# A change to a kernel

A Trainium2 kernel in raw Bass. Each change is traced through the code before it is run; then its result is given, and at the end why.

## The inputs

The reference program's inputs, by name, type and shape:

~~~text
x: float32 [1, 512, 1024]
ctx_2048: float32 [1, 8192, 1024]
mask_BxSxS2_ff0: float32 [1, 512, 8192]
L0_xattn_Wq: float32 [1024, 1024]
L0_xattn_bq: float32 [1024]
L0_xattn_Wk: float32 [1024, 1024]
L0_xattn_bk: float32 [1024]
L0_xattn_Wv: float32 [1024, 1024]
L0_xattn_bv: float32 [1024]
L0_attn_Wq: float32 [1024, 1024]
L0_attn_Wk: float32 [1024, 256]
L0_attn_Wv: float32 [1024, 256]
L0_attn_Wproj: float32 [1024, 1024]
L0_attn_q_gain: float32 [16]
L0_attn_q_A: float32 [1024, 16]
L0_attn_q_B: float32 [16, 1024]
L0_attn_k_A: float32 [1024, 16]
L0_attn_k_B: float32 [16, 256]
L0_attn_v_A: float32 [1024, 16]
L0_attn_v_B: float32 [16, 256]
L0_attn_p_A: float32 [1024, 16]
L0_attn_p_B: float32 [16, 1024]
L0_ffn_router_weight: float32 [16, 1024]
L0_ffn_e_bias: float32 [16]
L0_ffn_w_up: float32 [16, 1024, 512]
L0_ffn_w_down: float32 [16, 512, 1024]
L0_ffn_shared_up: float32 [1024, 2048]
L0_ffn_shared_down: float32 [2048, 1024]
~~~

## The kernel

This version passes the check below. Parts that the changes do not touch are left out, as marked.

~~~python
from contextlib import ExitStack
import numpy as np
import concourse.bass as bass
from concourse import mybir
F32 = mybir.dt.float32
F32R = mybir.dt.float32r
I32 = mybir.dt.int32
ALU = mybir.AluOpType
ACT = mybir.ActivationFunctionType
AX = mybir.AxisListType
P = 128
T = 512
D = 1024
TB = T // P
DB = D // P
W = 512
# ... lines 17 to 67 left out
def cross_projections(nc, block, m, ins, resid, QT, K, V, raw, at, kv_loaded, ident, ln, weff, weff_stored):
# ... lines 69 to 86 left out
    with ExitStack() as stage:
# ... lines 88 to 99 left out
        bank = m.psum("a_banks", [P, 8, W], stack=stage)
# ... lines 101 to 257 left out
        def _(dve):
# ... lines 259 to 267 left out
            def xt_lo(n):
# ... lines 269 to 280 left out
            xt_lo(0)
            xt_lo(1)
            x_stats(2)
            xt_lo(2)
            ln.norm(dve, 0, resid, resid, mean_var, rstd, 2)
            xt_lo(3)
            x_stats(3)
            xt_lo(4)
            ln.norm(dve, 0, resid, resid, mean_var, rstd, 3)
            xt_lo(5)
            weights_lo(1)
            xt_lo(6)
            xt_lo(7)
            dve.wait_ge(bias_loaded, 64)
            for g in range(GROUPS):
                if 1 <= g <= 4:
                    dve.wait_ge(block_loaded, 16 * g)
                    for i in range(4):
                        n = 4 * (g - 1) + i
                        dve.wait_ge(low_ready, n + 1)
                        dve.tensor_tensor(w_block[:, i, :], w_block[:, i, :], bank[:, 4 * ((g - 1) % 2) + i, :],
                                          ALU.add).then_inc(low_done, 1)
                if g == 5:
                    dve.wait_ge(weff_stored, 64)
                if 2 * g + 2 < HALVES:
                    weights_lo(2 * g + 2)
                for o in range(4 * g, 4 * g + 4):
                    i = o % 4
                    dve.wait_ge(out_ready, o + 1)
                    if o >= 2:
                        dve.wait_ge(out_lo, o - 1)
                    psum = bank[:, 4 * (g % 2) + i, :]
                    if g < 2:
                        op = dve.tensor_tensor(tmp[:, o % 2, :], psum, bv_rows[:, g * W:(g + 1) * W], ALU.add)
                    elif g < 4:
                        op = dve.tensor_scalar(tmp[:, o % 2, :], psum, b_cols[:, o - 8:o - 7], SCALE,
                                               ALU.add, ALU.mult)
                    else:
                        op = dve.tensor_scalar(tmp[:, o % 2, :], psum, b_cols[:, o - 8:o - 7], None, ALU.add)
                    op.then_inc(biased, 1)
                    dve.wait_ge(out_hi, o + 1)
                    dve.tensor_tensor(out_tile(o, False), tmp[:, o % 2, :], f32(out_tile(o, True)),
                                      ALU.subtract).then_inc(out_lo, 1)
                if 2 * g + 3 < HALVES:
                    weights_lo(2 * g + 3)
                if g == 0:
                    dve.tensor_copy(p_hi[0:3 * RANK, :, :], p_raw[0:3 * RANK, :, :]).then_inc(low_done, 1)
                    dve.wait_ge(low_done, 1)
                    for k in range(2):
                        dve.scalar_tensor_tensor(p_s[0:3 * RANK, k, :], f32(p_hi[0:3 * RANK, k, :]),
                                                 stack_mask[0:3 * RANK, k:k + 1], p_raw[0:3 * RANK, k, :],
                                                 ALU.mult, ALU.add).then_inc(low_done, 1)
        return out_lo
H, HKV, HD = 16, 4, 64
GROUP = H // HKV
RANK = 16
RMS_EPS = float(np.finfo(np.float32).eps)
MASKED = -1e30
PAIRS = H // 2
UNITS = TB * PAIRS
PIECES = 3 * TB
CHUNKS = 16
STEPS = TB * CHUNKS
SPLITS = STEPS - TB
BODY = 2 * TB
Y_BANK, FILL_BANK = 4, 5
MINC = 10
MAXC = (2 * T - 16) // P + 16
SEQ = (3, 2, 1, 0)
ORDER = ((0, 0), (0, 1), (0, 2), (0, 3), (1, 0), (2, 0), (1, 1), (2, 1), (1, 2), (1, 3), (2, 2), (2, 3))
AHEAD = 7
FILLED = PIECES - AHEAD
TAKEN = [3 * i + 3 for i in range(FILLED)]
PIECE_SLOTS = {5: 5, 6: 9, 7: 13, 8: 19, 9: 25, 10: 31, 11: 37}
ROWS_SLOTS = {8: 28, 9: 30, 10: 40, 11: 42, 12: 55, 13: 57}
FILL_PARTS = (((0, 1), (2,)), ((3, 4), (5,)), ((6,), (7,)))
def route_rows(pe, out, F, first, last, blocks=range(DB)):
    for e in blocks:
        w, rows = F["rw_pair"][:, e, :], slice(first, last)
        pe.matmul(out[:, rows], w, F["xT_hi"][:, e, rows], start=e == 0, stop=False)
        mm = pe.matmul(out[:, rows], w, F["xT_lo"][:, e, rows], start=False, stop=e == DB - 1)
    return mm
def attention(nc, block, m, ins, resid, QT, K, V, raw, s_sb, PT, at, kv_loaded, ident, y_dram, ln, d, F, weff, weff_stored,
              own_split):
    QT_hi, QT_lo = QT
    K_hi, K_lo = K
    V_hi, V_lo = V
    PT_hi, PT_lo = PT
    names = """masked rowmax newmax stats_ready exp_done pt_ready pt_hi pt_lo pv_ready acc_done sum_done
        kv_hi kv_split recip zeros_done y_cleared scores_ready""".split()
    b = {n: m.sem("b_" + n) for n in names}
    mask_loaded = [m.sem(f"b_mask_loaded{i}") for i in range(4)]
    names = """tab_loaded consts_done causal_done ab_loaded table_hi table_split
        xt_ready xt_hi xt_lo w_hi w_split group_done lr_ready lr_hi lr_lo
        out_ready piece_copied piece_out ms_done rms_done gained normed cos_done sin_done
        rotated qk_ready qk_read v_step vss vnorm vn_done
        s_ready s_masked s_max s_exp pt_ready pt_act pt_dve y_ready recip_done y_done
        yv dot along y_out add_done""".split()
    s = {n: m.sem("c_" + n) for n in names}
    with ExitStack() as stage:
        sb = lambda *a: m.sb(*a, stack=stage)
        neg_rowmax = sb("b_neg_rowmax", [P, 2])
        neg_max = sb("b_neg_max", [P, 2, TB])
        change = sb("b_change", [P, TB])
        alpha = sb("b_alpha", [P, TB])
        rowsum = sb("b_rowsum", [P, TB])
        total = sb("b_total", [P, TB])
        stats, mean_var = sb("c_stats", [P, TB, 2, 6]), sb("c_mean_var", [P, TB, 2])
        rstd, consts = sb("c_rstd", [P, TB]), sb("c_consts", [P, 3])
        cos, sin = sb("c_cos", [P, TB, HD // 2]), sb("c_sin", [P, TB, HD // 2])
        gain, causal = sb("c_gain", [P, H]), sb("c_causal", [P, P])
        stack_mask = sb("c_stack_mask", [P, 5])
        vss, ms = sb("c_vss", [P, TB * HKV]), sb("c_ms", [P, 3, 8])
        s_neg_max, s_rowsum, recip = sb("c_neg_max", [P, 2, 2]), sb("c_rowsum", [P, 2, 2]), sb("c_recip", [P, 4, 2])
        dots = sb("c_dots", [P, 2, GROUP])
        bank = F["bank"]
        S_ps, T_ps = bank[:, 0:2, :], bank[:, 2:4, :]
        zeros = at("c_zeros", [P, D], F32, "lr")
        lr_s, lr_lo = at("c_lr_s", [P, T], F32R, "lr"), at("c_lr_lo", [P, T], F32R, "lr", 2048)
        qT, y = at("c_qT", [P, PAIRS, T], F32, "QT_hi"), at("c_y", [P, TB, D], F32, "QT_lo")
        A_raw, A_hi, A_lo = (at("c_A_raw", [P, DB, P], F32, "QT_hi"), at("c_A_hi", [P, DB, P], F32R, "QT_hi", 4096),
                             at("c_A_lo", [P, DB, P], F32R, "QT_hi", 8192))
        B_raw = at("c_B_raw", [P, 3, W], F32, "QT_hi", 12288)
        B = at("c_B", [P, 3, 2, W], F32R, "QT_lo", 4096)
        B_m, B_s = B[:, :, 0, :], B[:, :, 1, :]
        kT = at("c_kT", [P, HKV, T], F32, "V_hi1")
        lr_hi = at("c_lr_hi", [P, T], F32R, "V_hi1")
        v_sb, vn = at("c_v", [P, TB, HKV * HD], F32, "V_hi1", 8192), at("c_vn", [P, TB, HKV * HD], F32, "V_hi1", 12288)
        key_piece, piece = at("c_key_piece", [P, TB, W], F32, "s_sb"), at("c_piece", [P, 3, W], F32, "V_lo1")
        sq, cosp = at("c_sq", [P, 2, W], F32, "V_lo1", 6144), at("c_cosp", [P, 2, W], F32, "V_lo1", 10240)
        along = at("c_along", [P, 2, GROUP * HD], F32, "V_lo1", 14336)
        p_sb, pT_sb = at("c_probs", [P, 2, 2, W], F32, "s_sb"), at("c_PT", [P, 2, 2, W], F32, "PT")
        v_sq = at("c_v_sq", [P, TB * HKV * HD], F32, "PT")
        xT_hi, xT_lo = (x[:, 0, :, :].rearrange("p b n -> p (b n)").rearrange("p (e t) -> p e t", t=T)
                        for x in (V_hi, V_lo))
        blocks = lambda ap: ap.rearrange("p (e t) -> p e t", t=P)
        def O_ps(u):
            return bank[:, 4 + 2 * (u % 2):6 + 2 * (u % 2), :].rearrange("p h n -> p (h n)")
        def split_tile(hi, u):
            par, q = (u // TB + 1) % 2, u % TB
            k, v = (K_hi, V_hi) if hi else (K_lo, V_lo)
            if q < 2:
                return k[:, par, 4 * q:4 * q + 4, :]
            return v[:, par, 2 * (q - 2):2 * (q - 2) + 2, :]
        def raw_tile(u):
            n = W if u % TB < 2 else D
            return raw[:, u % 2, :].rearrange("p (b n) -> p b n", n=n)
        def x_row(t):
            return raw[:, t // 2, (t % 2) * D:(t % 2 + 1) * D]
        def raw_loaded(eng, i, turn):
            eng.wait_ge(kv_loaded[i], 16 * (SPLITS // 2 + turn + 1))
        def w_piece(x, w):
            return x[:, (w // 2) % 2, 4 * (w % 2):4 * (w % 2) + 4, :]
        def w_raw(w):
            return raw[:, w % 2, :].rearrange("p (e n) -> p e n", n=W)
        def xt_tile(x, n):
            t, h = divmod(n % (2 * TB), 2)
            if n >= 2 * TB:
                t = SEQ[t]
            return x[:, 4 * h:4 * h + 4, t * P:(t + 1) * P]
        def xn_bank(n):
            return bank[:, (2, 3, 6, 7)[n % 4], :]
        def out_bank(o):
            return bank[:, 1 if o == 2 * TB - 2 else FILL_BANK, :]
        def xt_bank(n):
            if n < 2 * TB:
                return bank[:, n % 2, :]
            return bank[:, 0 if n == 4 * TB - 1 else Y_BANK, :]
        def heads(i):
            return HKV if i < TB else 8
        def tile_of(i):
            g, t = ORDER[i]
            return SEQ[t] if g else t
        def last_of(t):
            return ORDER.index((2, t))
        def piece_row(i):
            return key_piece[:, i, :] if i < TB else piece[:, (i - TB) % 3, :]
        def by_heads(row, i):
            return row[:, 0:heads(i) * HD].rearrange("p (h d) -> p h d", d=HD)
        def half(row, i, k):
            return by_heads(row, i)[:, :, k * 32:(k + 1) * 32]
        def piece_bank(i):
            return bank[:, (2, 3, 4, 5, 7, 6, 4)[i] if i < AHEAD else FILL_BANK, :]
        def turn_bank(i):
            return bank[:, i % 2 if i < 5 else Y_BANK, :]
        def keys_of(u):
            return (SEQ[u // PAIRS] + 1) * P
        def s_banks(u):
            return bank[:, 2:4, :] if u % 2 == 0 else bank[:, 6:8, :]
        def slot_read(eng, k):
            for j, at_slot in PIECE_SLOTS.items():
                if at_slot == k:
                    eng.wait_ge(s["qk_read"], j + 1)
                    return True
            for n, at_slot in ROWS_SLOTS.items():
                if at_slot == k:
                    eng.wait_ge(s["xt_lo"], n + 1)
                    return True
            return False
        def passes(engine, step, after):
            for u in range(BODY):
                step(0, u, u)
            with engine.Fori(1, STEPS // BODY - 1) as it:
                for u in range(BODY):
                    step(it * BODY, u, BODY)
            last = STEPS - BODY
            for u in range(BODY):
                step(last, u, last + u)
            after(STEPS)
        @block.sync
        def _(sp):
            def load(base, u):
                sp.wait_ge(b["kv_split"], base + (u - 1))
                sp.dma_start(raw[:, u % 2, :], ins["kv"][base + u]).then_inc(kv_loaded[u % 2], 16)
            with sp.Fori(1, SPLITS // 2) as it:
                for u in range(2):
                    load(it * 2, u)
            def load_weights(w):
                if w == 6:
                    sp.wait_ge(weff_stored, 64)
                sp.dma_start(raw[:, w % 2, :], ins["attn_w"][w] if w < 6 else weff[w - 6]
                             ).then_inc(kv_loaded[w % 2], 16)
            sp.wait_ge(b["kv_split"], SPLITS)
            load_weights(0)
            load_weights(1)
            for i in range(2):
                sp.wait_ge(s["w_split"], i + 1)
                sp.dma_start(raw[:, i, :].rearrange("p (t d) -> p t d", d=D),
                             ins["x"][2 * i:2 * i + 2].rearrange("t p d -> p t d")).then_inc(kv_loaded[i], 16)
            sp.wait_ge(b["scores_ready"], STEPS)
            sp.dma_start(A_raw[:, :, :], ins["attn_A"]).then_inc(s["ab_loaded"], 16)
            sp.dma_start(B_raw[:, :, :], ins["attn_B"]).then_inc(s["ab_loaded"], 16)
            sp.wait_ge(s["xt_ready"], TB)
            load_weights(2)
            sp.wait_ge(s["xt_ready"], 2 * TB)
            load_weights(3)
            for w in range(4, 10):
                sp.wait_ge(s["w_split"], w - 1)
                load_weights(w)
            sp.wait_ge(s["qk_ready"], PIECES)
            for i in range(2):
                sp.dma_start(F["s_raw"][:, i, :], ins["shared_w"][i]).then_inc(d[f"s_loaded{i}"], 16)
        @block.gpsimd
        def _(pool):
            for u in range(4):
                pool.wait_ge(own_split, 8 if u < 2 else 21 + u)
                pool.dma_start(s_sb[:, u, :], ins["mask"][u]).then_inc(mask_loaded[u], 16)
            pool.memset(zeros[:, :], 0.0).then_inc(b["zeros_done"], 1)
            pool.dma_start(cos[:, :, :], ins["cos"]).then_inc(s["tab_loaded"], 16)
            pool.dma_start(sin[:, :, :], ins["sin"]).then_inc(s["tab_loaded"], 16)
            pool.dma_start(gain[:, :], ins["gain"].to_broadcast([P, H])).then_inc(s["tab_loaded"], 16)
            pool.dma_start(stack_mask[:, :], ins["stack_mask"]).then_inc(s["tab_loaded"], 16)
            for i, c in enumerate((LN_EPS, -0.5, 0.5)):
                pool.memset(consts[:, i:i + 1], c).then_inc(s["consts_done"], 1)
# ... lines 535 to 581 left out
            def tables():
                pool.wait_ge(s["piece_out"], PIECES)
                pool.wait_ge(s["qk_ready"], PIECES)
# ... lines 585 to 626 left out
        def _(pe):
# ... lines 628 to 649 left out
            def values(base, u, known):
                par, qb = (u // TB) % 2, u % TB
                pe.wait_ge(b["pt_lo"], base + (u + 1))
                if known >= TB and qb == 0:
                    pe.wait_ge(b["kv_split"], base + u)
                if known >= 2:
                    pe.wait_ge(b["acc_done"], base + (u - 1))
                for k in range(4):
                    for h in range(2):
                        mm = matmul_3pass(bank[:, 4 + 2 * (u % 2) + h, :],
                                          PT_hi[:, u % 2, k * P:(k + 1) * P],
                                          PT_lo[:, u % 2, k * P:(k + 1) * P],
                                          V_hi[:, par, k, h * W:(h + 1) * W],
                                          V_lo[:, par, k, h * W:(h + 1) * W],
                                          first=k == 0, last=k == 3)(pe)
                mm.then_inc(b["pv_ready"], 1)
            def step(base, u, known):
# ... lines 667 to 669 left out
                if known >= 2:
                    values(base, u - 2, known - 2)
            def turn_x(t):
                for h in range(2):
                    n = 2 * t + h
                    pe.wait_ge(ln.xn_done, TB + t + 1)
                    if n >= 2:
                        pe.wait_ge(s["xt_lo"], n - 1)
# ... lines 678 to 684 left out
            def after(n):
                transpose(0, n - 1, n - 1)
                values(0, n - 2, n - 2)
                turn_x(0)
                values(0, n - 1, n - 1)
# ... lines 690 to 699 left out
            def low_rank():
                pe.wait_ge(s["table_split"], 1)
                pe.wait_ge(s["xt_lo"], 2 * TB)
# ... lines 703 to 718 left out
            def turn_piece(i):
                pe.wait_ge(s["rotated"], i + 1)
                if 2 <= i < 5:
                    pe.wait_ge(s["qk_read"], i - 1)
                if i == 5:
                    pe.wait_ge(s["piece_copied"], AHEAD)
                for k in range(4):
                    mm = pe.transpose(turn_bank(i)[:, k * P:(k + 1) * P],
                                      piece_row(i)[:, k * P:(k + 1) * P], ident[:, :])
                mm.then_inc(s["qk_ready"], 1)
            pe.wait_ge(s["xt_lo"], 2)
# ... lines 730 to 732 left out
            pe.wait_ge(s["xt_lo"], 4)
            project(0, 1, 0, DB, piece_bank(1))
            turn_x(3)
            pe.wait_ge(s["xt_lo"], 6)
# ... lines 737 to 745 left out
            project_low(5)
            turn_piece(0)
            turn_piece(1)
            pe.wait_ge(s["piece_copied"], 3)
            project(1, SEQ[1], 0, DB, piece_bank(6))
            project_low(6)
            turn_piece(2)
            turn_piece(3)
            turn_piece(4)
            def heads_scores(u):
                qb, p = divmod(u, PAIRS)
                n = keys_of(u)
                if u >= 2:
                    pe.wait_ge(s["s_exp"], u - 1)
                if u == 1:
                    pe.wait_ge(s["piece_copied"], 6)
                if u % PAIRS in (0, 4):
                    pe.wait_ge(s["qk_read"], ORDER.index((1 + p // 4, qb)) + 1)
                for h in range(2):
                    rows = slice(HD * h, HD * h + HD)
                    mm = pe.matmul(s_banks(u)[:, h, 0:n], qT[rows, p, SEQ[qb] * P:(SEQ[qb] + 1) * P],
                                   kT[rows, 2 * p // GROUP, 0:n], start=True, stop=True)
                mm.then_inc(s["s_ready"], 1)
            def heads_transpose(u):
                pe.wait_ge(s["s_exp"], u + 1)
                if u >= 1:
                    pe.wait_ge(s["pt_act"], u)
                    pe.wait_ge(s["pt_dve"], u)
                else:
                    pe.wait_ge(s["qk_read"], 5)
                for h in range(2):
                    for k in range(keys_of(u) // P):
                        mm = pe.transpose(bank[:, h, k * P:(k + 1) * P],
                                          p_sb[:, u % 2, h, k * P:(k + 1) * P], ident[:, :])
                mm.then_inc(s["pt_ready"], 1)
            def heads_values(u):
                g = 2 * (u % PAIRS) // GROUP
                pe.wait_ge(s["pt_act"], u + 1)
                pe.wait_ge(s["pt_dve"], u + 1)
                if u == 0:
                    pe.wait_ge(s["piece_copied"], AHEAD)
                k = 2 * (u + 2)
                if not slot_read(pe, k) and not slot_read(pe, k - 1) and u >= 1:
                    pe.wait_ge(s["y_done"], u)
                keys = keys_of(u) // P
                for h in range(2):
                    for k in range(keys):
                        mm = pe.matmul(bank[:, Y_BANK, h * HD:(h + 1) * HD],
                                       pT_sb[:, u % 2, h, k * P:(k + 1) * P], v_sb[:, k, g * HD:(g + 1) * HD],
                                       start=k == 0, stop=k == keys - 1)
                mm.then_inc(s["y_ready"], 1)
            def turn_y(n):
                t, h = divmod(n - 2 * TB, 2)
                pe.wait_ge(s["y_out"], HKV * (t + 1))
                for i in range(4):
                    e = 4 * h + i
                    mm = pe.transpose(xt_bank(n)[:, i * P:(i + 1) * P], y[:, t, e * P:(e + 1) * P], ident[:, :])
                mm.then_inc(s["xt_ready"], 1)
            def slot(k):
                if k not in PIECE_SLOTS.values() and k not in ROWS_SLOTS.values():
                    return
                step = k // 2
                if k % 2 or not slot_read(pe, k - 1):
                    if step - 1 - (k % 2 == 0) >= 1:
                        pe.wait_ge(s["y_done"], step - 1 - (k % 2 == 0))
                for i, at_slot in PIECE_SLOTS.items():
                    if at_slot == k:
                        turn_piece(i)
                for n, at_slot in ROWS_SLOTS.items():
                    if at_slot == k:
                        turn_y(n)
            def fill(st, part):
                n, third = divmod(st if st < 3 * FILLED else st - 1, 3)
                if st == 3 * FILLED:
                    return
                blocks_of = FILL_PARTS[third][part]
                for e in blocks_of:
                    if n >= FILLED:
                        output(n - FILLED, e, e + 1)
                        continue
                    i = AHEAD + n
                    g, t = ORDER[i]
                    if e == 0:
                        pe.wait_ge(s["piece_copied"], i if n else TB)
                    mm = project(g, tile_of(i), e, e + 1, bank[:, FILL_BANK, :])
                    if e == DB - 1:
                        if t == TB - 1:
                            mm.then_inc(s["group_done"], 1)
                        project_low(i)
            def output(o, first, last):
                t, c = divmod(o, 2)
                for e in range(first, last):
                    if e % 4 == 0:
                        pe.wait_ge(s["xt_lo"], 2 * TB + 2 * t + e // 4 + 1)
                    if e == 0:
                        pe.wait_ge(s["add_done"], min(o, 2 * TB - 2)) if o else pe.wait_ge(s["piece_copied"], PIECES)
                    mm = project(3 + c, SEQ[t], e, e + 1, out_bank(o))
                if last == DB:
                    mm.then_inc(s["out_ready"], 1)
            for st in range(UNITS + 2):
                slot(2 * st)
                if st < UNITS:
                    heads_scores(st)
                if 1 <= st <= UNITS:
                    heads_transpose(st - 1)
                if st >= 2:
                    heads_values(st - 2)
                fill(st, 0)
                slot(2 * st + 1)
                fill(st, 1)
            def turn_xn(t):
                pe.wait_ge(ln.xn_done, 2 * TB + t + 1)
                for h in range(2):
                    n = 2 * t + h
                    if n >= 4:
                        pe.wait_ge(d["xt_lo_done"], n - 3)
                    for i in range(4):
                        e = 4 * h + i
                        mm = pe.transpose(xn_bank(n)[:, i * P:(i + 1) * P], F["xn"][:, SEQ[t], e * P:(e + 1) * P],
                                          ident[:, :])
                    mm.then_inc(d["xt_ready"], 1)
            turn_xn(0)
            pe.wait_ge(s["y_done"], UNITS)
            turn_y(4 * TB - 2)
            turn_y(4 * TB - 1)
            turn_xn(1)
            output(6, 0, DB)
            output(7, 0, DB)
            turn_xn(2)
            pe.wait_ge(d["xt_lo_done"], 4)
            pe.wait_ge(d["rw_split"], 1)
            route_rows(pe, bank[:, Y_BANK, :], F, 2 * P, T, range(4))
            turn_xn(3)
            route_rows(pe, bank[:, Y_BANK, :], F, 2 * P, T, range(4, DB))
        @block.scalar
        def _(act):
# ... lines 882 to 940 left out
            def square_piece(i):
# ... lines 942 to 946 left out
                elif i:
# ... lines 948 to 956 left out
            def turned_piece(i):
# ... lines 958 to 960 left out
                act.activation(dst, blocks(turn_bank(i)), ACT.Copy).then_inc(s["qk_read"], 1)
            def pt_act(u):
                n = keys_of(u)
# ... lines 964 to 967 left out
            def exps(u):
                n = keys_of(u)
# ... lines 970 to 1001 left out
            def slot(k):
                for i, at_slot in PIECE_SLOTS.items():
                    if at_slot == k:
                        turned_piece(i)
                for n, at_slot in ROWS_SLOTS.items():
                    if at_slot == k:
# ... lines 1008 to 1027 left out
            def shared_hi(i):
                act.wait_ge(d[f"s_loaded{i}"], 16)
                act.wait_ge(s["out_ready"], PIECES + 2 * TB - 1)
# ... lines 1031 to 1046 left out
        def _(dve):
# ... lines 1048 to 1139 left out
            def xt_lo(n):
                dve.wait_ge(s["xt_hi"], n + 1)
                dve.tensor_tensor(xt_tile(xT_lo, n), blocks(xt_bank(n)), f32(xt_tile(xT_hi, n)),
                                  ALU.subtract).then_inc(s["xt_lo"], 1)
# ... lines 1144 to 1187 left out
            def maxima(u):
                n = keys_of(u)
# ... lines 1190 to 1197 left out
            def pt_dve(u):
                n = keys_of(u)
# ... lines 1200 to 1206 left out
            def take_y(u):
# ... lines 1208 to 1210 left out
                dve.tensor_tensor(y[:, qb, p * P:(p + 1) * P].rearrange("p (h d) -> p h d", d=HD),
                                  bank[:, Y_BANK, 0:P].rearrange("p (h d) -> p h d", d=HD),
# ... lines 1213 to 1224 left out
            def add_out(o):
                t, c = divmod(o, 2)
                t = SEQ[t]
                dve.wait_ge(s["out_ready"], PIECES + o + 1)
                dve.tensor_tensor(resid[:, t, c * W:(c + 1) * W], resid[:, t, c * W:(c + 1) * W],
                                  out_bank(o), ALU.add).then_inc(s["add_done"], 1)
            def half_stats(t, h):
                dve.wait_ge(s["add_done"], 2 * t + h + 1)
# ... lines 1233 to 1247 left out
            xt_lo(0)
            xt_lo(1)
# ... lines 1250 to 1253 left out
            xt_lo(2)
            xt_lo(3)
# ... lines 1256 to 1258 left out
            for n in range(4, 8):
                xt_lo(n)
# ... lines 1261 to 1284 left out
            def slot(k):
                for n, at_slot in ROWS_SLOTS.items():
                    if at_slot == k:
                        xt_lo(n)
# ... lines 1289 to 1328 left out
            xt_lo(4 * TB - 2)
            xt_lo(4 * TB - 1)
# ... lines 1331 to 1369 left out
def ffn_semaphores(m):
    names = """s_loaded0 s_loaded1 s_hi s_split unit_ready unit_relu unit_square unit_hi unit_lo unit_added
# ... lines 1372 to 1375 left out
        rows_read add_done out_stored""".split()
# ... lines 1377 to 1401 left out
def ffn(nc, block, m, ins, resid, ident, xn_dram, y_dram, ln, out, s, F):
    rows_loaded = [m.sem(f"d_rows{t}") for t in range(TB)]
    with ExitStack() as stage:
# ... lines 1405 to 1434 left out
        bank = F["bank"]
        H_BANK, A_BANK, X_BANK, Y_BANK, LOGIT_BANK = 2, 3, 4, 6, 4
        lgt = bank[:, 7, :].rearrange("p (t n) -> p t n", n=P)
        before = bank[:, 6, 0:TB * E].rearrange("p (t e) -> p t e", e=E)
# ... lines 1439 to 1448 left out
        def shared_piece_free(eng, i, before_last=None):
            if i == 6:
                eng.wait_ge(s["logits_ready"], 1)
            elif 12 <= i < 16:
                eng.wait_ge(s["unit_ready"], i - 11)
            elif 16 <= i < 20:
                eng.wait_ge(s["unit_ready"], 24)
            elif 20 <= i < 24:
                eng.wait_ge(s["unit_ready"], 24 + i - 19)
            elif 24 <= i < 28:
                eng.wait_ge(s["unit_ready"], 36)
            elif i >= 28:
# ... lines 1461 to 1465 left out
        def unit_bank_free(eng, n):
            if n >= 4 and n not in (42, 43):
# ... lines 1468 to 1470 left out
                else:
                    eng.wait_ge(s["unit_added"], downs_before(b + 1))
# ... lines 1473 to 1592 left out
        def _(pe):
# ... lines 1594 to 1652 left out
            def down(c, k, first):
# ... lines 1654 to 1656 left out
                for f in range(4):
                    pe.wait_ge(s["e_split"], k + f + 1)
                    for h in range(2):
                        cols = slice(h * W, (h + 1) * W)
                        mm = matmul_3pass(bank[:, Y_BANK + h, :], eaT_hi[:, f, :], eaT_lo[:, f, :],
# ... lines 1662 to 1695 left out
            pe.wait_ge(s["unit_added"], 8)
# ... lines 1697 to 1747 left out
        def _(act):
# ... lines 1749 to 1790 left out
            def y(c, k_end):
# ... lines 1792 to 1794 left out
                act.activation(wide(y_sb[:, :]), bank[:, Y_BANK:Y_BANK + 2, :], ACT.Copy).then_inc(s["y_done"], 1)
# ... lines 1796 to 1845 left out
                    shared_hi(20)
                for j in range(4):
                    expert_hi(12 + 8 * c + j, 4 + 2 * c, j, 4)
                    if c == 4 and j == 1:
                        load_shared(22)
                if c == 3:
                    unit(24)
                    load_shared(19)
                if c == 4:
                    shared_hi(21)
                    unit(27)
                    load_shared(23)
                    shared_hi(22)
                y(c, 12 + 8 * c)
                if c == 3:
                    shared_hi(18)
                for j in range(4):
                    expert_hi(16 + 8 * c + j, 5 + 2 * c, j, 0)
                    if c == 2 and j == 1:
                        shared_hi(16)
                if c == 3:
                    unit(25)
                    shared_hi(19)
                    load_shared(20)
                    unit(26)
                if c == 4:
                    shared_hi(23)
                if c == 6:
                    shared_hi(24)
                    shared_hi(25)
            last = last_chunk(act)
            with act.Fori(STATIC, last - 1) as c:
                a_hi(c)
                relu(c + 1, c * 8 + 8)
                rows_hi(c + 2)
                for j in range(4):
                    expert_hi(c * 8 + (12 + j), c * 2 + 4, j, 4)
                y(c, c * 8 + 12)
                for j in range(4):
                    expert_hi(c * 8 + (16 + j), c * 2 + 5, j, 0)
            prev = chunk_before_last(act)
            unit(36)
            shared_hi(26)
            a_hi(prev)
            relu(last, prev * 8 + 8)
            for j in range(4):
                expert_hi(prev * 8 + (12 + j), prev * 2 + 4, j, 4)
            shared_hi(27)
            unit(37)
            y(prev, prev * 8 + 12)
            a_hi(last)
            shared_hi(28, prev)
            unit(38)
            shared_hi(29, prev)
            y(last, last * 8 + 8)
            shared_hi(30, prev)
            unit(39)
            shared_hi(31, prev)
            for t in range(TB - 1):
                act.wait_ge(s["add_done"], t + 1)
                act.dma_start(out[t], resid[:, t, :]).then_inc(s["out_stored"], 16)
            for c in range(2):
                act.wait_ge(s["unit_added"], 31 + c)
                act.wait_ge(s["add_done"], TB)
                act.dma_start(out[TB - 1][:, c * W:(c + 1) * W],
                              resid[:, TB - 1, c * W:(c + 1) * W]).then_inc(s["out_stored"], 16)
            act.wait_ge(s["out_stored"], 16 * (TB + 1))
        @block.vector
        def _(dve):
            steps = [0]
            def step(op):
                steps[0] += 1
                op.then_inc(s["route"], 1)
                dve.wait_ge(s["route"], steps[0])
            def shared_lo(i):
                hi, lo = shared_place(i)
                dve.wait_ge(s["s_hi"], i + 1)
                dve.tensor_tensor(lo, s_raw[:, i % 2, :], f32(hi), ALU.subtract).then_inc(s["s_split"], 1)
            def unit_lo(n):
                o, i = up_index(n), n % UNITS_A_GROUP
                if o >= UP_UNITS:
                    dve.wait_ge(s["unit_square"], o - UP_UNITS + 1)
                dve.wait_ge(s["unit_hi"], o + 1)
                square = F["a_first"][:, i, :] if o < UP_UNITS else a_u[:, :]
                dve.tensor_tensor(aT_lo[:, i, :], square, f32(aT_hi[:, i, :]),
                                  ALU.subtract).then_inc(s["unit_lo"], 1)
            def add_unit(n):
                t, c = divmod(n % UNITS_A_GROUP - UP_UNITS, 2)
                dve.wait_ge(s["unit_ready"], n + 1)
                if n >= UNITS_A_GROUP:
                    dve.wait_ge(s["unit_added"], downs_before(n) - 7)
                dst = resid[:, t, c * W:(c + 1) * W]
                dve.tensor_tensor(dst, dst, unit_bank(n), ALU.add).then_inc(s["unit_added"], 1)
            def expert_lo(k, j, first):
                dve.wait_ge(s["e_hi"], k + 1)
                dve.tensor_tensor(e_lo[:, first + j, :], e_raw[:, j, :], f32(e_hi[:, first + j, :]),
                                  ALU.subtract).then_inc(s["e_split"], 1)
            def rows_lo(c):
                for h in range(2):
                    dve.wait_ge(s["tx_hi"], c * 2 + h + 1)
                    part = slice(4 * h, 4 * h + 4)
                    dve.tensor_tensor(xgT_lo[:, part, :], blocks(bank[:, X_BANK + h, :]),
                                      f32(xgT_hi[:, part, :]), ALU.subtract).then_inc(s["tx_lo"], 1)
            def a_lo(c):
                dve.wait_ge(s["ta_hi"], c + 1)
                dve.tensor_tensor(eaT_lo[:, :, :], blocks(bank[:, A_BANK, :]), f32(eaT_hi[:, :, :]),
                                  ALU.subtract).then_inc(s["ta_lo"], 1)
            def first_of_max(out, x, top, key, rank, shape):
                whole = top.unsqueeze(2).to_broadcast(shape)
                step(dve.tensor_reduce(top, x, AX.X, ALU.max))
                step(dve.tensor_tensor(key, x, whole, ALU.is_equal))
                step(dve.tensor_tensor(key, key, rank, ALU.mult))
                step(dve.tensor_reduce(top, key, AX.X, ALU.max))
                step(dve.tensor_tensor(out, key, whole, ALU.is_equal))
            by_group = lambda x: x.rearrange("p t (g k) -> p (t g) k", k=GSZ)
            flat = lambda x: x.rearrange("p t g -> p (t g)")
            gshape, sshape, eshape = [P, TB * EG, GSZ], [P, TB, EG], [P, TB, E]
            srank = rank[:, E - EG:E].unsqueeze(1).to_broadcast(sshape)
            erank = rank[:, :].unsqueeze(1).to_broadcast(eshape)
            G = {n: x[:, :, :] for n, x in (("max", gmax), ("score", gscore), ("left", gleft), ("key", gkey),
                                            ("pick", gpick), ("mask", gmask))}
            def route_scores():
                dve.wait_ge(s["lg_read"], 2)
# ... lines 1969 to 2059 left out
            add_unit(4)
            add_unit(5)
            route_slots()
            add_unit(6)
            add_unit(7)
            route_lanes()
            shared_lo(8)
            add_unit(8)
            add_unit(9)
            route_tokens()
            shared_lo(9)
            add_unit(10)
            shared_lo(10)
            add_unit(11)
# ... lines 2074 to 2091 left out
            add_unit(16)
            add_unit(17)
            for j in range(4):
                expert_lo(8 + j, j, 0)
            for c in range(STATIC):
# ... lines 2097 to 2102 left out
                for j in range(4):
                    expert_lo(12 + 8 * c + j, j, 4)
                    if c == 5 and j == 1:
                        add_unit(28)
                        add_unit(29)
                    if c == 6 and j == 1:
                        add_unit(32)
                        add_unit(33)
                if c < 3:
                    add_unit(18 + 2 * c)
                if c == 3:
                    unit_lo(24)
                    shared_lo(18)
                if c == 4:
                    shared_lo(21)
                    unit_lo(27)
                    shared_lo(22)
                for j in range(4):
                    expert_lo(16 + 8 * c + j, j, 0)
                    if c == 2 and j == 1:
                        shared_lo(16)
                if c < 3:
                    add_unit(19 + 2 * c)
                if c == 3:
                    unit_lo(25)
                    shared_lo(19)
                    unit_lo(26)
                if c == 4:
                    shared_lo(23)
                if c == 5:
                    add_unit(30)
                    add_unit(31)
                if c == 6:
                    add_unit(34)
                    add_unit(35)
                    shared_lo(24)
                    shared_lo(25)
            last = last_chunk(dve)
            with dve.Fori(STATIC, last - 1) as c:
                a_lo(c)
                rows_lo(c + 2)
                for j in range(4):
                    expert_lo(c * 8 + (12 + j), j, 4)
                for j in range(4):
                    expert_lo(c * 8 + (16 + j), j, 0)
            shared_lo(26)
            unit_lo(36)
            a_lo(chunk_before_last(dve))
            for j in range(4):
                expert_lo(last * 8 + (4 + j), j, 4)
            shared_lo(27)
            unit_lo(37)
            a_lo(last)
            shared_lo(28)
            unit_lo(38)
            shared_lo(29)
            shared_lo(30)
            unit_lo(39)
            shared_lo(31)
            def add_rows(t):
                dve.wait_ge(rows_loaded[t], 16 * TOPK)
                for k in range(TOPK):
                    i = TOPK * t + k
                    if k:
                        dve.wait_ge(s["rows_read"], t + 1)
                    else:
                        dve.wait_ge(s["unit_added"], 24 + 2 * min(t + 1, TB - 1))
                    op = dve.scalar_tensor_tensor(resid[:, t, :], rows[i], weights[:, k, t:t + 1],
                                                  resid[:, t, :], ALU.mult, ALU.add)
                    op.then_inc(s["rows_read"] if k == 0 else s["add_done"], 1)
            for n in range(40, 43):
                add_unit(n)
            add_rows(0)
            add_unit(43)
            add_rows(1)
            add_unit(44)
            add_unit(45)
            add_rows(2)
            add_rows(3)
            dve.wait_ge(s["add_done"], TB)
            for n in range(46, 48):
                add_unit(n)
def build(nc, ins, out):
    xn_dram = nc.dram_tensor("xn_dram", (T, D), F32, kind="Internal").ap()
    weff = nc.dram_tensor("weff_dram", (4, P, 4 * W), F32, kind="Internal").ap()
    y_dram = nc.dram_tensor("y_dram", (MAXC * P, D), F32, kind="Internal").ap()
    with ExitStack() as stack:
        m = Memory(nc, stack)
        resid = m.sb("resid", [P, TB, D])
        ident = m.sb("ident", [P, P])
        ln = LayerNorm(m)
        with ExitStack() as stage:
            sizes = {"QT_hi": 16384, "QT_lo": 16384, "K_hi": 32768, "V_hi": 32768, "K_lo": 32768, "V_lo": 32768,
                     "raw": 16384, "s_sb": 8192, "PT": 8192, "lr": 4096}
            arena = m.sb("arena", [P, sum(sizes.values()) // 4], stack=stage)
            starts, end = {}, nc.sbuf_base - sum(sizes.values())
            for n, size in sizes.items():
                starts[n], end = end, end + size
            starts["V_hi1"], starts["V_lo1"] = starts["V_hi"] + 16384, starts["V_lo"] + 16384
            def at(name, shape, dt, region, extra=0):
                return nc.alloc_sbuf_tensor_at(name, shape, dt, offset=starts[region] + extra)
            QT = [at(n, [P, DB, T], F32R, n) for n in ("QT_hi", "QT_lo")]
            K = [at(n, [P, 2, DB, W], F32R, n) for n in ("K_hi", "K_lo")]
            V = [at(n, [P, 2, 4, D], F32R, n) for n in ("V_hi", "V_lo")]
            raw = at("raw", [P, 2, 2048], F32, "raw")
            s_sb = at("b_scores", [P, 4, W], F32, "s_sb")
            PT = [at(n, [P, 2, W], F32R, "PT", i * 4096) for i, n in enumerate(("b_PT_hi", "b_PT_lo"))]
            kv_loaded = [m.sem(f"kv_loaded{i}") for i in range(2)]
            weff_stored = m.sem("weff_stored")
            block = stage.enter_context(nc.Block())
            own_split = cross_projections(nc, block, m, ins, resid, QT, K, V, raw, at, kv_loaded, ident, ln, weff, weff_stored)
            d, F = ffn_semaphores(m), ffn_tiles(m, at, stage)
            F["bank"] = m.psum("banks", [P, 8, W], stack=stage)
            attention(nc, block, m, ins, resid, QT, K, V, raw, s_sb, PT, at, kv_loaded, ident, y_dram, ln, d, F, weff, weff_stored,
                      own_split)
            ffn(nc, block, m, ins, resid, ident, xn_dram, y_dram, ln, out, d, F)
def lay_out(a):
    f = np.float32
    c = np.ascontiguousarray
    col = lambda v: v.reshape(DB, P).T
    pieces = lambda w, cols: w.reshape(-1, 4, P, cols, W).transpose(3, 0, 2, 1, 4).reshape(-1, P, 4 * W)
    x, ctx = a["x"][0], a["ctx_2048"][0]
    past = ctx[:ctx.shape[0] - T]
    k = past.reshape(-1, T, 2, 4, P).transpose(0, 2, 4, 3, 1).reshape(-1, 2, P, 4 * W)
    v = past.reshape(-1, 2, 2, P, D).transpose(0, 1, 3, 2, 4).reshape(-1, 2, P, 2 * D)
    mask = a["mask_BxSxS2_ff0"][0].reshape(TB, P, -1, W).transpose(2, 0, 1, 3)
    att = lambda n: a["L0_attn_" + n]
    ffn = lambda n: a["L0_ffn_" + n]
    A, B, low_p = np.zeros((D, P), f), np.zeros((P, 3 * W), f), np.zeros((3 * RANK, 2, D), f)
    for i in range(3):
        A[:, 32 * i:32 * i + 16], A[:, 32 * i + 16:32 * i + 32] = att("k_A"), att("v_A")
        B[32 * i:32 * i + 16, 0:256], B[32 * i + 16:32 * i + 32, 256:512] = att("k_B"), att("v_B")
        low_p[16 * i:16 * i + 16, 0], low_p[16 * i:16 * i + 16, 1] = att("p_A").T, att("p_B")
    A[:, 96:112], A[:, 112:128] = att("q_A"), att("q_A")
    B[96:112, 512:], B[112:128, 512:] = att("q_B"), att("q_B")
    low = np.zeros((P, 5), f)
    low[64:96, 0] = low[32:64, 1] = low[112:128, 1] = low[16:32, 2] = low[32:48, 3] = -1.0
    low[96:112, 4] = 1.0
    up = ffn("shared_up").reshape(DB, P, 4, 4, P).transpose(2, 3, 1, 0, 4).reshape(4, 4, P, D)
    down = ffn("shared_down").reshape(4, 4, P, D)
# ... lines 2243 to 2269 left out
def kernel(**inputs):
    import concourse.bacc as bacc
    from concourse.bass_utils import run_bass_kernel_spmd
    arrays = lay_out({n: np.asarray(v) for n, v in inputs.items()})
    nc = bacc.Bacc("TRN2", target_bir_lowering=False, num_devices=1, dynamic_dma_scratch_size=8192)
    ins = {n: nc.dram_tensor(n, v.shape, mybir.dt.from_np(v.dtype), kind="ExternalInput").ap()
           for n, v in arrays.items()}
# ... lines 2277 to 2280 left out
~~~

## The check

Each version is built for the chip and then run in the instruction-level simulator with its race detector on. The run must end, and the outputs must be finite and agree with the reference within bounds. A version can fail by a data race, a semaphore race, a deadlock, NaN or inf, wrong values, a read of memory that it has not written, or a refusal by the build. The simulator fills memory that was never written with NaN and refuses most reads of bytes that still belong to an earlier tile.

## Change 1, to the kernel above

~~~diff
--- before.py
+++ after.py
@@ -352,6 +352,7 @@
 FILLED = PIECES - AHEAD
 TAKEN = [3 * i + 3 for i in range(FILLED)]
 PIECE_SLOTS = {5: 5, 6: 9, 7: 13, 8: 19, 9: 25, 10: 31, 11: 37}
+FREE_BANKS = {10: 6, 11: 7, 12: 6, 13: 7}
 ROWS_SLOTS = {8: 28, 9: 30, 10: 40, 11: 42, 12: 55, 13: 57}
 FILL_PARTS = (((0, 1), (2,)), ((3, 4), (5,)), ((6,), (7,)))
 def route_rows(pe, out, F, first, last, blocks=range(DB)):
@@ -445,6 +446,8 @@
         def xt_bank(n):
             if n < 2 * TB:
                 return bank[:, n % 2, :]
+            if n in FREE_BANKS:
+                return bank[:, FREE_BANKS[n], :]
             return bank[:, 0 if n == 4 * TB - 1 else Y_BANK, :]
         def heads(i):
             return HKV if i < TB else 8
@@ -462,18 +465,20 @@
         def piece_bank(i):
             return bank[:, (2, 3, 4, 5, 7, 6, 4)[i] if i < AHEAD else FILL_BANK, :]
         def turn_bank(i):
-            return bank[:, i % 2 if i < 5 else Y_BANK, :]
+            return bank[:, i % 2 if i < 5 else 7 if i == PIECES - 1 else Y_BANK, :]
         def keys_of(u):
             return (SEQ[u // PAIRS] + 1) * P
         def s_banks(u):
+            if keys_of(u) <= W // 2:
+                return bank[:, 2:4, u % 2 * (W // 2):(u % 2 + 1) * (W // 2)]
             return bank[:, 2:4, :] if u % 2 == 0 else bank[:, 6:8, :]
         def slot_read(eng, k):
             for j, at_slot in PIECE_SLOTS.items():
-                if at_slot == k:
+                if at_slot == k and j < PIECES - 1:
                     eng.wait_ge(s["qk_read"], j + 1)
                     return True
             for n, at_slot in ROWS_SLOTS.items():
-                if at_slot == k:
+                if at_slot == k and n not in FREE_BANKS:
                     eng.wait_ge(s["xt_lo"], n + 1)
                     return True
             return False
@@ -802,18 +807,25 @@
                     mm = pe.transpose(xt_bank(n)[:, i * P:(i + 1) * P], y[:, t, e * P:(e + 1) * P], ident[:, :])
                 mm.then_inc(s["xt_ready"], 1)
             def slot(k):
-                if k not in PIECE_SLOTS.values() and k not in ROWS_SLOTS.values():
-                    return
+                for i, at_slot in PIECE_SLOTS.items():
+                    if at_slot == k:
+                        if i < PIECES - 1:
+                            y_bank_free(k)
+                        turn_piece(i)
+                for n, at_slot in ROWS_SLOTS.items():
+                    if at_slot == k:
+                        if n not in FREE_BANKS:
+                            y_bank_free(k)
+                        elif n == 11:
+                            pe.wait_ge(s["qk_read"], PIECES)
+                        elif n > 11:
+                            pe.wait_ge(s["xt_lo"], n - 1)
+                        turn_y(n)
+            def y_bank_free(k):
                 step = k // 2
                 if k % 2 or not slot_read(pe, k - 1):
                     if step - 1 - (k % 2 == 0) >= 1:
                         pe.wait_ge(s["y_done"], step - 1 - (k % 2 == 0))
-                for i, at_slot in PIECE_SLOTS.items():
-                    if at_slot == k:
-                        turn_piece(i)
-                for n, at_slot in ROWS_SLOTS.items():
-                    if at_slot == k:
-                        turn_y(n)
             def fill(st, part):
                 n, third = divmod(st if st < 3 * FILLED else st - 1, 3)
                 if st == 3 * FILLED:
~~~

### Trace

1. Hunks in order.
 - `FREE_BANKS` is new: turns 10 and 12 go to bank 6, turns 11 and 13 to bank 7.
 - `xt_bank` uses it, so those four turns leave bank 4 (`Y_BANK`).
 - `turn_bank(11)` moves from bank 4 to bank 7.
 - `s_banks(u)`, when `keys_of(u) <= 256`, gives banks 2 and 3 for every unit: columns 0:256 for even u, 256:512 for odd u.
 - `slot_read` no longer answers for piece 11 or rows 10 to 13.
 - `slot` is split, with `y_bank_free(k)` called only where bank 4 is still the target. New waits are `qk_read >= 12` before turn 11, and `xt_lo >= n - 1` before turns 12 and 13.

2. Numbers. TB=4, PAIRS=8, UNITS=32, PIECES=12. `keys_of` is 512 for u 0..7, 384 for 8..15, 256 for 16..23, 128 for 24..31. The new score layout therefore starts at u=16. The last user of banks 6 and 7 as scores is u=15.

3. Is bank 7 free for piece 11? `PIECE_SLOTS[11]` is 37, so st=18. At st=16 `heads_transpose(15)` ran `pe.wait_ge(s["s_exp"], 16)`, so the exponentials of unit 15 have finished. Later scores no longer go to banks 6 and 7. The printed helpers give those banks no other user in this span: fills use 5, values use 4, transposes use 0 and 1. Piece 11 may enter.

4. Are the row turns ordered among themselves? Turn 10 at slot 40 (st=20) enters bank 6 with no new wait, and the same `s_exp >= 16` covers it. Turn 11 at slot 42 enters bank 7 after `qk_read >= 12`, which the scalar copy of piece 11 increments. Turn 12 at slot 55 waits `xt_lo >= 11`, the completion of `xt_lo(10)`. Turn 13 at slot 57 waits `xt_lo >= 12`, that of `xt_lo(11)`. The Vector subtraction itself waits `xt_hi >= n + 1`, so the scalar read is finished too. Off by one? `xt_lo(n)` brings the count to n+1, so turn 12 needs 11 and turn 13 needs 12. The constants agree.

5. Did bank 4 lose a wait? For u=17, k=38: `slot_read(38)` and `slot_read(37)` are now both false, so `heads_values(17)` waits `y_done >= 17`, the drain of unit 16. For u=18, 19 (k=40, 42) the waits become `y_done >= 18` and `>= 19`. For u=26, 27 (k=56, 58; slots 55, 57) they become 26 and 27. Slots 28 and 30 still call `y_bank_free`: at k=28, step=14, the wait is `y_done >= 12`, and the last values issued were u=11, which brings the count to 12. Bank 4 stays guarded.

6. Can the new waits stall for ever? `qk_read >= 12` needs the scalar copy of piece 11, and the turn that feeds it sits at slot 37, ahead of 42 in PE order. `xt_lo >= 11` needs the Vector slot of turn 10, at 40, ahead of 55. The scalar and Vector `slot(k)` loops keep their places. The printed lines form no cycle.

7. Does the tail reuse banks safely? `turn_xn(0)` writes banks 2 and 3, which now also hold scores 31. `heads_transpose(31)` at st=32 has waited `s_exp >= 32`. `turn_xn(1)` writes banks 6 and 7 after `pe.wait_ge(s["y_done"], UNITS)`. On the Vector side slot 57 belongs to a pass before the last `take_y`, though the Vector step loop is left out. `turn_y(15)` keeps bank 0.

8. Now the shared score banks, trip u=16. `heads_scores(16)` waits `s_exp >= 15` and writes banks 2 and 3, columns 0:256. Unit 14 was their last reader and is finished. It raises `s_ready` to 17. `heads_transpose(15)` then waits `s_exp >= 16`. `heads_values(14)` waits only for unit 14's probabilities and drains.

9. Trip u=17. Does anything keep readers of unit 16 out of banks 2 and 3? The wait is `if u >= 2: pe.wait_ge(s["s_exp"], u - 1)`, so `s_exp >= 16`, the exponentials of unit 15. The output is `s_banks(17)[:, h, 0:256]`, banks 2 and 3 at columns 256:512. Unit 16's maxima on Vector become ready on `s_ready` 17, and they and its exponentials on Scalar read columns 0:256 of the same two banks over the same 128 partitions. Before the change unit 17 wrote banks 6 and 7, so this lag of one unit was harmless.

10. Could another PE wait between scores 16 and scores 17 close it? At st=16 come `heads_transpose(15)` (`s_exp` 16, and `pt_act`, `pt_dve` 15), `heads_values(14)` (`pt` counts 15, `y_done` 14), fills, then slots 33 and 34, neither in a table. The fills at st=16 are `n >= FILLED` work: n=5, `output(0, ...)`, waiting on `xt_lo` 9 and `piece_copied` 12. None of these is raised by a reader of score 16. The first PE wait for unit 16's exponentials is `heads_transpose(16)`, `s_exp >= 17`, issued after `heads_scores(17)`.

11. Are disjoint columns enough? The PSUM page of the Trainium skill says TensorE writing while VectorE or ScalarE reads the same bank and quadrant raises PSUM_COLLISION even at disjoint columns, and guards must go by bank, not address. So no. The halves separate bytes, while the two accesses stay in one bank.

12. A middle trip, u=24: the wait is `s_exp >= 23`, with unit 23 still being read at columns 256:512 while 24 writes 0:256 of the same banks. Last, u=31: `s_exp >= 30`, unit 30 possibly still read. Every u from 17 repeats the pattern. Vector work on unit u may likewise meet Scalar's exponentials of u-1 there; those bodies are left out.

13. Would accumulation bits also spoil values? Each score matmul is a single one with `start=True, stop=True`. Clearing the bank's bits leaves unit u-1's data intact, and nothing later accumulates onto it. Values are not changed by that route. Width fits: n is at most 256 in a 256-column slice.

14. Weighing. The new row banks, the bank 4 waits and the tail close. What remains open is `heads_scores(u)` for u >= 17 against the reads of unit u-1 in banks 2 and 3, ordered by no printed semaphore and recurring on fifteen units. The doubt left is whether the detector works by bank or by bytes. The forecast is a PSUM bank conflict, first met at unit 17.

Verdict before the run: it fails with a data race (chance of passing: 22 in 100).

### Result

The version failed with a data race.

~~~text
PsumBankConflict: PSUM bank conflict (core 0): PE WRITE(banks) and the earlier DVE READ(banks) both use PSUM bank 2, partitions 0-31, and nothing orders them: the earlier instruction is DVE instruction #798 and engine PE is only synchronized with DVE instructions through #795.
Prior Instruction I-6187 : DVE TensorReduce wait:S[c_s_masked]>=17 out=[dt.float32@c_neg_max_set:[[4, 128], [1, 2]]] in=[dt.float32@banks_set+1024:[[4096, 128], [512, 2], [1, 256]]] op=AluOpType.max axis=AxisListType.X negate=True  update:S[c_s_max]++1
Current Instruction I-3948 :  PE Matmult wait:S[c_s_exp]>=16 out=[dt.float32@banks_set+1280:[[4096, 128], [1, 256]]] in=[dt.float32@c_kT_1229_set:[[2048, 64], [1, 256]], dt.float32@c_qT_1222_set+640:[[4096, 64], [1, 128]]] start_tensor_calc=True stop_tensor_calc=True tile_size=(64, 128) tile_position=(0, 0) 
~~~

## Trying a fix

Step 9 found it: Matmult writes unit 17's half of bank 2 after `s_exp` 16, while TensorReduce #798 reads unit 16's; PE knows DVE through #795. From unit 17, scores need `s_exp >= u`. Packing both heads into one bank would mix row tiles.

~~~diff
--- before.py
+++ after.py
@@ -762,5 +762,5 @@
                 n = keys_of(u)
                 if u >= 2:
-                    pe.wait_ge(s["s_exp"], u - 1)
+                    pe.wait_ge(s["s_exp"], u if keys_of(u - 1) <= W // 2 else u - 1)
                 if u == 1:
                     pe.wait_ge(s["piece_copied"], 6)
~~~

For units 17 to 31 the wait now counts the exponentials of unit u-1, which likely follow its maxima, so banks 2 and 3 have no reader left. Unit 16 still needs only unit 14. `heads_transpose(u - 1)` already takes the same count right after these scores, so a deadlock needs unit u-1's exponentials to depend on unit u's scores, which is unlikely. The remaining risk is a hidden fault in the moved row turns. Chance of passing: 86 in 100.

The patched version passed the check.

The pass confirms that waiting for unit u-1's exponentials closes the conflict without a deadlock; the patched version was not run on a chip. That the exponentials follow the maxima rests on left-out lines, as the forecast's "likely" says. The patch cures the fault and keeps the row banks. It gives up the overlap of unit u's scores with unit u-1's reads from u=17, so the column halves no longer buy any.

## Why change 1 failed

The deciding rule is on the Trainium skill's PSUM page: guard by bank and quadrant, since disjoint columns still collide. Before the change, `return bank[:, 2:4, :] if u % 2 == 0 else bank[:, 6:8, :]` served every unit, so the wait for `u - 1` exponentials cleared the last user of the same pair, unit u-2. On a chip, an overlap would give status 1004 and mostly wrong data for the reader, by that page.

The trace in hindsight. The verdict before the run was right: step 9 found the pair and step 11 supplied the rule. Four details are wrong.
- Step 10: "`y_done` 14" is false. For u=14, k=32, and `slot_read(pe, 31)` finds piece 10, so the wait is `qk_read >= 11`. Step 8's "probabilities and drains" has the same slip.
- Step 10 also puts slot 34 at st=16; `slot(2 * st)` calls it at st=17. Neither the wait nor the slot covers unit 16's reads.
- Step 9: "become ready on `s_ready` 17" is false for the maximum, whose printed wait is `S[c_s_masked]>=17`.
- Step 12: "24 writes 0:256" is false. `keys_of(24)` is 128, so unit 24 writes columns 0:128 of its half. The banks are still those that unit 23 is read from, so the conflict stands.

The first result settles step 14's doubt: the checker goes by bank. The patched version keeps the new row banks, the bank 4 waits and the tail, and its pass agrees with the conclusions of steps 3 to 7, though the Scalar and Vector loops behind them are left out.

To carry over. When a change packs two alternating PSUM buffers into column halves of one bank, recheck the writer's wait against the previous unit's readers: a lag of one unit that was safe across separate banks can be a bank conflict within one, where the write and the read touch the same quadrant.
